# A change to a kernel

A Trainium2 kernel in raw Bass. Each change is traced through the code before it is run; then its result is given, and at the end why.

## The inputs

From the reference program:

~~~python
kernel_name = 'mk_adj_seq_d2_adj_256_977db7'
~~~

The reference program's inputs, by name, type and shape:

~~~text
x: float32 [64, 256, 256]
adj: int32 [64, 256, 256]
L0_gnn_Wq: float32 [256, 256]
L0_gnn_bq: float32 [256]
L0_gnn_Wk: float32 [256, 256]
L0_gnn_bk: float32 [256]
L0_gnn_Wv: float32 [4, 256, 256]
L0_gnn_bv: float32 [4, 256]
L0_gnn_Wo: float32 [256, 256]
L0_gnn_bo: float32 [256]
L0_gnn_W1: float32 [256, 1024]
L0_gnn_b1: float32 [1024]
L0_gnn_W2: float32 [1024, 256]
L0_gnn_b2: float32 [256]
L0_gnn_g1: float32 [256]
L0_gnn_beta1: float32 [256]
L0_gnn_g2: float32 [256]
L0_gnn_beta2: float32 [256]
L1_gnn_Wq: float32 [256, 256]
L1_gnn_Wk: float32 [256, 256]
L1_gnn_Wv: float32 [256, 256]
L1_gnn_Wffn: float32 [256, 512]
L1_gnn_g1: float32 [256]
L1_gnn_b1: float32 [256]
L1_gnn_g2: float32 [256]
L1_gnn_b2: float32 [256]
~~~

## The kernel

This version passes the check below. Parts that the changes do not touch are left out, as marked.

~~~python
from contextlib import ExitStack, nullcontext
import concourse.bass as bass
from concourse import mybir
ALU = mybir.AluOpType
ACT = mybir.ActivationFunctionType
F32 = mybir.dt.float32
F16 = mybir.dt.float16
BF16 = mybir.dt.bfloat16
I32 = mybir.dt.int32
AX_X = mybir.AxisListType.X
P = 128
B = 64
N = 256
D = 256
H = 8
DH = D // H
FF = 1024
DC = D // P
NT = N // P
HQ = P // DH
EPS = 1e-5
NEG = -9e15
ALPHA = 0.2
U = 8
def back(b, k):
    return b[0] + (b[1] - k) // U, (b[1] - k) % U
def number(b):
    return b[0] * U + b[1]
def exists(b):
    return not isinstance(b[0], int) or 0 <= number(b) < B
def count(b, per, n):
    return b[0] * (U * per) + (b[1] * per + n)
def uses(b, slots):
    return b[0] * (U // slots) + (b[1] // slots + 1)
def after(b, per, n):
    if isinstance(b[0], int) and number(b) < 0:
        return None
    return count(b, per, n)
# ... lines 39 to 41 left out
    part = dram[bass.ds(number(b), 1)]
# ... lines 43 to 53 left out
def attention_layer(nc, layer, x_in, x_out, adj, w, scr, consts, other_edges=None, general=False):
# ... lines 55 to 71 left out
    XB = 2 if first else U
# ... lines 73 to 76 left out
        AT = {"load": 0, "xh": 2, "xl": 2, "edges": 8, "q": 5, "q_hi": 6, "q_lo": 7, "k": 6, "k_hi": 7, "k_lo": 8,
              "store_qk": 9, "mask": 13, "res": 16, "S": 13, "resb": 24, "hs": 25, "turn": 26,
              "hh": 27, "hl": 28, "out": 29, "y": 30, "stats1": 34, "z": 36, "affine": 37, "store": 38}
        for n, at in enumerate((8, 9, 10, 11) if general else (8, 11)):
            AT.update({f"n{n}": at, f"nat{n}": at + 1, f"vh{n}": at + 2, f"vl{n}": at + 2})
    else:
        AT = {"load": 0, "xT": 3, "xT_hi": 4, "xT_lo": 5, "q": 6, "q_hi": 7, "q_lo": 8, "k": 7, "k_hi": 8, "k_lo": 9,
              "n0": 10, "n0_hi": 11, "n0_lo": 12,
              "store_qk": 10, "mask": 6, "S": 13, "hs": 26, "stats0": 27, "z1": 29, "turn": 30, "zt": 31, "hh": 33,
              "hl": 33, "out": 34, "y": 36, "stats1": 37, "res": 32, "z": 42, "affine": 42, "store": 44}
    MAX_LAG, EXP_LAG, TURN_LAG, LOW_LAG, VALUE_LAG = (0, 1, 2, 3, 4) if first else (1, 2, 3, 4, 5)
    use_name = [what if what != "n" else f"n{arg[0] * NHALF + arg[1]}" for what, arg in plan]
    STEPS_TAIL = AT["store"] // H
    def due(t, h, stage_name):
        at = AT[stage_name]
        b = back(t, at // H)
        return b if at % H == h and exists(b) else None
    def head_due(t, h, lag):
        k = (h - AT["S"] - lag) % H
        return back(t, (AT["S"] + lag + k - h) // H), k
    sems = []
    with ExitStack() as ctx:
        def sb(name, shape, dt):
            return ctx.enter_context(nc.sbuf_tensor(L + name, shape, dt))
        def psum(name, shape, dt=F32):
            return ctx.enter_context(nc.psum_tensor(L + name, shape, dt))
        def sem(name):
            sems.append(nc.alloc_semaphore(L + name))
            return sems[-1]
# ... lines 106 to 111 left out
        ident = sb("ident", [P, P], F32)
# ... lines 113 to 117 left out
        x_sb = sb("x_sb", [P, U, NT, D], F32)
        adj_sb = sb("adj_sb", [P, 2, NT, N], I32)
        xh = sb("xh", [P, XB, DC, N], F16)
        xl = sb("xl", [P, XB, DC, N], F16)
        qk = sb("qk", [P, 2, 4, DC * N], F16)
        stack = sb("stack", [P, 2, 2, HQ, DC * N], F16)
# ... lines 124 to 126 left out
        mask = sb("mask", [P, 2, masks, NT * N], F16) if first else sb("mask", [P, 2, NT * N], BF16)
# ... lines 128 to 130 left out
        prob = sb("prob", [P, 2, NT, N], F32)
# ... lines 132 to 134 left out
        rinv = sb("rinv", [P, NT, H], F32)
        hs = sb("hs", [P, 2, NT, D], F32)
        hh = sb("hh", [P, DC, N], F16)
        hl = sb("hl", [P, DC, N], F16)
        res = sb("res", [P, 2, NT, D], F32)
        resb = sb("resb", [P, 2, NT, D], F32)
        z1 = sb("z1", [P, NT, D], F32)
# ... lines 142 to 149 left out
        score = [psum(f"score{i}", [P, NT, N]) for i in range(2)]
        tprob = [psum(f"tprob{i}", [P, NT, N]) for i in range(2)]
        heads = psum("heads", [P, NT, D])
        proj = [psum(f"proj{i}", [P, 512]) for i in range(2)]
        back_bank = psum("back_bank", [P, 512])
# ... lines 155 to 160 left out
            ones = sb("ones", [P, P], F16)
# ... lines 162 to 166 left out
        x_loaded = [sem(f"x_loaded{i}") for i in range(U)]
# ... lines 168 to 170 left out
        stack_loaded = [sem(f"stack_loaded{i}") for i in range(2)]
# ... lines 172 to 175 left out
        proj_done = sem("proj_done")
# ... lines 177 to 180 left out
        scores_done = sem("scores_done")
        relu_done = sem("relu_done")
        max_done = sem("max_done")
        exp_done = sem("exp_done")
# ... lines 185 to 188 left out
        values_done = sem("values_done")
        rinv_ready = sem("rinv_ready")
        hs_ready = sem("hs_ready")
        hs_turned = sem("hs_turned")
        zt_ready = sem("zt_ready")
        hh_ready = sem("hh_ready")
        hl_ready = sem("hl_ready")
        out_done = sem("out_done")
        res_ready = sem("res_ready")
        y_ready = sem("y_ready")
# ... lines 199 to 202 left out
        z1_ready = sem("z1_ready")
        z_ready = sem("z_ready")
        affine = sem("affine")
# ... lines 206 to 220 left out
        def head_count(b, h, k=0):
            bb, hh_ = head_before(b, h, k)
            return after(bb, H, hh_ + 1)
# ... lines 224 to 500 left out
                    nc.gpsimd.tensor_tensor(s["root"][:], s["var"][:], minus_halves[:], ALU.pow).then_inc(root_chain[k], 1)
# ... lines 502 to 795 left out
def attention_first(nc, x_in, x_out, adj, w, scr, scr_m, consts, other_edges):
    PAIRS = H // 2
    L = "a_"
    MROWS = 2 * H
    SHIFT = 4096.0
    KQ = 3 * DH
    KS = KQ + 2
    RING = 4
    XS = 4
    AT = {"load": 0, "xh": 4, "xl": 5, "q": 7, "k": 9, "v0": 11, "v1": 13, "q_hi": 8, "k_hi": 10, "q_lo": 8, "k_lo": 10,
          "v0_out": 12, "v1_out": 14, "adj": 10, "store_qk": 11, "edges": 15, "S": 16, "max": 17, "mask": 22,
          "turn_max": 24, "m_hi": 25, "m_lo": 25, "store_m": 26, "ST": 29, "exp": 30, "masked": 31, "values": 34, "res": 36,
          "evac": 41, "turn_sum": 42, "rinv": 43, "spread": 44, "resb": 45, "norm": 46, "hh": 46, "hl": 47, "out": 48, "y": 49,
          "stats": 50, "z": 52, "affine": 53, "store": 54}
    STEPS_TAIL = AT["store"] // H
    def due(t, h, stage_name):
        at = AT[stage_name]
        b = back(t, at // H)
        return b if at % H == h and exists(b) else None
# ... lines 815 to 825 left out
        def sb(name, shape, dt):
            return ctx.enter_context(nc.sbuf_tensor(L + name, shape, dt))
        def psum(name, shape, dt=F32):
            return ctx.enter_context(nc.psum_tensor(L + name, shape, dt))
        def sem(name):
            sems.append(nc.alloc_semaphore(L + name))
            return sems[-1]
# ... lines 833 to 838 left out
        ident = sb("ident", [P, P], F32)
# ... lines 840 to 843 left out
        pick = sb("pick", [P, 2, DH], F32)
        minus_half = sb("minus_half", [P, 1], F32)
        ones = sb("ones", [P, P], F16)
        x_sb = sb("x_sb", [P, XS, NT, D], F32)
        adj_sb = sb("adj_sb", [P, 2, NT, N], I32)
        xh = sb("xh", [P, 2, DC, N], F16)
        xl = sb("xl", [P, 2, DC, N], F16)
        qk = sb("qk", [P, 2, 4, DC * N], F16)
        stack = sb("stack", [P, RING, 2, HQ, DC * N], F16)
        values = sb("values", [P, RING, NT, 2 * D], F32)
        mask = sb("mask", [P, 2, NT * N], F16)
        neg_max = sb("neg_max", [P, 2, P], F32)
        max_32 = sb("max_32", [MROWS, P], F32)
        max_rows = sb("max_rows", [MROWS, 2, 2, P], F16)
        prob = sb("prob", [P, PAIRS, 2, NT * N], F32)
        linked = sb("linked", [P, PAIRS, 2, NT * N], F32)
        sums_sb = sb("sums_sb", [P, N], F32)
        heads_sb = sb("heads_sb", [P, DC, N], F32)
        rinv = sb("rinv", [P, NT, DC, HQ], F32)
        rinv_wide = sb("rinv_wide", [P, NT, DC, HQ * DH], F32)
        heads_n = sb("heads_n", [P, DC, N], F32)
        hh = sb("hh", [P, DC, N], F16)
        hl = sb("hl", [P, DC, N], F16)
        res = sb("res", [P, 2, NT, D], F32)
# ... lines 868 to 880 left out
        score = psum("score", [P, 2, NT, N])
        score_t = psum("score_t", [P, 2, NT, N])
        heads_t = psum("heads_t", [P, DC, N])
        sums_t = psum("sums_t", [P, 512])
        proj = psum("proj", [P, 512])
        back_bank = psum("back_bank", [P, 512])
# ... lines 887 to 891 left out
        x_loaded = [sem(f"x_loaded{i}") for i in range(XS)]
# ... lines 893 to 895 left out
        stack_loaded = [sem(f"stack_loaded{i}") for i in range(RING)]
        max_stored = [sem(f"max_stored{i}") for i in range(2)]
        max_loaded = [sem(f"max_loaded{i}") for i in range(RING)]
# ... lines 899 to 901 left out
        proj_done = sem("proj_done")
        qk_high = sem("qk_high")
        qk_low = sem("qk_low")
        v_ready = sem("v_ready")
# ... lines 906 to 910 left out
        scores_done = sem("scores_done")
        max_done = sem("max_done")
        max_turned = sem("max_turned")
        max_out = sem("max_out")
        max_high = sem("max_high")
        max_low = sem("max_low")
        scores_t_done = sem("scores_t_done")
        exp_done = sem("exp_done")
        link_done = sem("link_done")
        values_done = sem("values_done")
        sums_out = sem("sums_out")
        heads_out = sem("heads_out")
        sums_turned = sem("sums_turned")
        rinv_ready = sem("rinv_ready")
# ... lines 925 to 927 left out
        hh_ready = sem("hh_ready")
        hl_ready = sem("hl_ready")
        out_done = sem("out_done")
        res_ready = sem("res_ready")
        y_ready = sem("y_ready")
# ... lines 933 to 936 left out
        z_ready = sem("z_ready")
# ... lines 938 to 1368 left out
def attention_second(nc, x_in, x_out, adj, adj_t, w, scr, scr_m, consts):
    L = "b_"
    MROWS = 2 * H
    SHIFT = 4096.0
    KQ = 3 * DH
    KS = KQ + 2
    RING = 4
# ... lines 1376 to 1387 stand in the diff
        b = back(t, at // H)
        return b if at % H == h and exists(b) else None
    def head_due(t, h, stage_name):
# ... lines 1391 to 1403 stand in the diff
    with ExitStack() as ctx:
        def sb(name, shape, dt):
            return ctx.enter_context(nc.sbuf_tensor(L + name, shape, dt))
        def psum(name, shape, dt=F32):
            return ctx.enter_context(nc.psum_tensor(L + name, shape, dt))
        def sem(name):
            sems.append(nc.alloc_semaphore(L + name))
            return sems[-1]
# ... lines 1412 to 1417 left out
        ident = sb("ident", [P, P], F32)
        far_ident = sb("far_ident", [P, P], BF16)
        ones = sb("ones", [P, P], F16)
        pick = sb("pick", [P, 2, DH], F32)
# ... lines 1422 to 1426 left out
        x_sb = sb("x_sb", [P, XS, NT, D], F32)
        adj_sb = sb("adj_sb", [P, 2, NT, N], I32)
        adjt_sb = sb("adjt_sb", [P, 2, NT, N], I32)
        xh = sb("xh", [P, XB, DC, N], F16)
        xl = sb("xl", [P, XB, DC, N], F16)
        qk = sb("qk", [P, 2, 4, DC * N], F16)
        stack = sb("stack", [P, RING, 2, HQ, DC * N], F16)
        values = sb("values", [P, RING, NT, D], F32)
        mask = sb("mask", [P, 2, NT, N], BF16)
        linked = sb("linked", [P, 2, NT, N], F16)
        any_link = sb("any_link", [P, 2, N], F16)
        far = sb("far", [P, RING, NT, N], BF16)
        junk = sb("junk", [P, 2, NT, N], BF16)
        neg_max = sb("neg_max", [P, 2, MROWS], F32)
        neg_some = sb("neg_some", [P, 2, MROWS], F32)
# ... lines 1442 to 1447 stand in the diff
        hs = sb("hs", [P, 2, NT, D], F32)
        z1 = sb("z1", [P, NT, D], F32)
        hh = sb("hh", [P, DC, N], F16)
        hl = sb("hl", [P, DC, N], F16)
        res = sb("res", [P, 2, NT, D], F32)
# ... lines 1453 to 1460 left out
        score = [psum(f"score{i}", [P, NT, N]) for i in range(2)]
        score_t = [psum(f"score_t{i}", [P, NT, N]) for i in range(2)]
        heads_t = psum("heads_t", [P, DC, N])
        sums_t = psum("sums_t", [P, 512])
        proj = psum("proj", [P, 512])
        back_bank = psum("back_bank", [P, 512])
# ... lines 1467 to 1485 left out
        qk_low = sem("qk_low")
        q_zeroed = sem("q_zeroed")
        v_ready = sem("v_ready")
        linked_ready = sem("linked_ready")
        counted = sem("counted")
        any_ready = sem("any_ready")
        far_ready = sem("far_ready")
        mask_ready = sem("mask_ready")
        scores_done = sem("scores_done")
        max_done = sem("max_done")
        some_done = sem("some_done")
        offset_done = sem("offset_done")
        max_turned = sem("max_turned")
        max_high = sem("max_high")
        max_low = sem("max_low")
        scores_t_done = sem("scores_t_done")
# ... lines 1502 to 1507 stand in the diff
        sums_turned = sem("sums_turned")
        rinv_ready = sem("rinv_ready")
        heads_turned = sem("heads_turned")
        hs_ready = sem("hs_ready")
        z1_ready = sem("z1_ready")
        z_turned = sem("z_turned")
        hh_ready = sem("hh_ready")
        hl_ready = sem("hl_ready")
        out_done = sem("out_done")
        y_ready = sem("y_ready")
# ... lines 1518 to 1521 left out
        z_ready = sem("z_ready")
        affine = sem("affine")
# ... lines 1524 to 1596 left out
        def _(act):
            act.dma_start(ident[:], consts["ident"]).then_inc(consts_in, 16)
            act.dma_start(vcol[:], w["vcol"]).then_inc(consts_in, 16)
            act.dma_start(vrow[:], w["vrow"].unsqueeze(0).to_broadcast([P, 3, D])).then_inc(consts_in, 16)
            for n, (dst, src) in enumerate(wlist):
                act.wait_ge(w_loaded[n], 16)
                if n == HEADS_W:
                    act.wait_ge(scaled, 1)
                nc.scalar.activation(dst[:, 0], stage[:, n], ACT.Copy).then_inc(split_h, 1)
# ... lines 1606 to 1626 stand in the diff
                        nc.scalar.activation(sums_sb[:], sums_t[:, 0:N], ACT.Copy).then_inc(sums_out, 1)
                        nc.scalar.activation(heads_sb[:], heads_t[:], ACT.Copy).then_inc(heads_out, 1)
                    for j, name in enumerate(("q", "k")):
                        if bp := due(t, h, name + "_hi"):
                            i = bp[1] % 2
                            act.wait_ge(proj_done, count(bp, 4, j + 2))
# ... lines 1633 to 1638 stand in the diff
                            act.wait_ge(out_done, n)
                        nc.scalar.activation(xh[:, bx[1]], proj[:],
# ... lines 1641 to 1647 stand in the diff
                        i = bg[1] % 2
                        act.wait_ge(root_chain[0], count(bg, ROOTS, ROOTS))
                        if (n := after(back(bg, 1), 1, 1)) is not None:
                            act.wait_ge(z_turned, n)
                        for tt in range(NT):
                            last = nc.scalar.activation(z1[:, tt], hs[:, i, tt], ACT.Identity, scale=nw[0]["root"][:, tt:tt + 1],
                                                        bias=shift[0][:, tt:tt + 1])
                        last.then_inc(z1_ready, 1)
# ... lines 1656 to 1671 left out
        def _(pool):
            pool.wait_ge(prep, PREP)
            def root(b, k, used):
                s = nw[k]
                pool.wait_ge(seed_chain[k], count(b, SEEDS, SEEDS))
                if (n := after(back(b, 1), 1, 1)) is not None:
                    pool.wait_ge(used, n)
                nc.gpsimd.tensor_tensor(s["root"][:], s["var"][:], minus_halves[:], ALU.pow).then_inc(root_chain[k], 1)
                pool.wait_ge(root_chain[k], count(b, ROOTS, 1))
# ... lines 1681 to 1697 stand in the diff
                        nc.gpsimd.tensor_tensor(z[:, i], z[:, i], vrow[:, 0:1].to_broadcast([P, NT, D]), ALU.mult).then_inc(affine, 1)
                        pool.wait_ge(affine, count(bz, AFF, 1))
                        if exists(back(bz, 2)):
                            pool.wait_ge(out_stored[i], uses(back(bz, 2), 2) * 16)
                        nc.gpsimd.tensor_tensor(z_out[:, i], z[:, i], vrow[:, 1:2].to_broadcast([P, NT, D]), ALU.add).then_inc(affine, 1)
                        pool.wait_ge(affine, count(bz, AFF, 2))
                        pool.wait_ge(res_loaded[i], uses(bz, 2) * 16)
                        nc.gpsimd.tensor_tensor(z_out[:, i], z_out[:, i], res[:, i], ALU.add).then_inc(affine, 1)
            run_steps(pool, step, STEPS_TAIL)
        @block.vector
        def _(dve):
# ... lines 1709 to 1732 left out
            def norm_stats(b, k, src, ready):
# ... lines 1734 to 1744 left out
                last.then_inc(mv_ready[k], 1)
                dve.wait_ge(mv_ready[k], count(b, 1, 1))
                nc.vector.tensor_scalar(s["var"][:], mv[k][:, :, 1], EPS, None, ALU.add).then_inc(seed_chain[k], 1)
# ... lines 1748 to 1753 stand in the diff
                        if (n := after(back(bg, 2), 1, 1)) is not None:
                            dve.wait_ge(z_ready, n)
                        nc.vector.tensor_tensor(y[:, i], back_bank[:].rearrange("p (t n) -> p t n", t=NT),
                                                out_row[:].unsqueeze(1).to_broadcast([P, NT, D]), ALU.add).then_inc(y_ready, 1)
                    if bv := due(t, h, "rinv"):
                        dve.wait_ge(sums_turned, count(bv, 1, 1))
                        if (n := after(back(bv, 1), 1, 1)) is not None:
# ... lines 1761 to 1773 stand in the diff
                        if exists(back(bm, -2)):
                            dve.wait_ge(counted, count(back(bm, -2), 1, 1))
                        if exists(back(bm, 2)):
                            dve.wait_ge(max_stored[i], uses(back(bm, 2), 2) * 16)
                        nc.vector.tensor_scalar(max_rows[:, i, 0], back_bank[0:MROWS, N:N + P], 1.0 / SHIFT, None, ALU.mult).then_inc(max_high, 1)
                        dve.wait_ge(max_high, count(bm, 1, 1))
                        nc.vector.scalar_tensor_tensor(out=max_rows[:, i, 1], in0=back_bank[0:MROWS, N:N + P], scalar=1.0 / SHIFT,
                                                       in1=max_rows[:, i, 0], op0=ALU.mult, op1=ALU.subtract).then_inc(max_low, 1)
# ... lines 1782 to 1807 left out
                    if bv := due(t, h, "hs"):
# ... lines 1809 to 1813 left out
                        nc.vector.tensor_tensor(hs[:, i].rearrange("p t (h d) -> p (t h) d", h=H),
                                                back_bank[:].rearrange("p (th d) -> p th d", d=DH),
                                                rinv[:].rearrange("p t c a -> p (t c a)").unsqueeze(2).to_broadcast([P, NT * H, DH]),
                                                ALU.mult).then_inc(hs_ready, 1)
                    if bx := due(t, h, "xl"):
                        r = bx[1]
                        dve.wait_ge(xh_ready, count(bx, 1, 1))
                        nc.vector.tensor_tensor(xl[:, r], proj[:].rearrange("p (c n) -> p c n", c=DC), xh[:, r], ALU.subtract).then_inc(xl_ready, 1)
                    for j, name in enumerate(("q", "k")):
                        if bp := due(t, h, name + "_lo"):
# ... lines 1824 to 1840 stand in the diff
                        if (n := after(back(ba, 2), 1, 1)) is not None:
                            dve.wait_ge(far_ready, n)
                        nc.vector.tensor_scalar(linked[:, i], adjt_sb[:, i], 0.0, None, ALU.is_gt).then_inc(linked_ready, 1)
                    if ba := due(t, h, "mask"):
                        i = ba[1] % 2
                        dve.wait_ge(adj_loaded[i], uses(ba, 2) * 16)
                        if (n := after(back(ba, 2), H, H)) is not None:
# ... lines 1848 to 1855 left out
        def _(pe):
            pe.wait_ge(w_loaded[HEADS_W], 16)
            pe.wait_ge(prep, 4)
            for d in range(DC):
                last = nc.tensor.matmul(back_bank[:, 0:D], shift_wide[:, d], stage[:, HEADS_W, d], start=d == 0, stop=d == DC - 1)
            last.then_inc(row_made, 1)
            pe.wait_ge(prep, PREP)
            def three(out, lhs_h, lhs_l, rhs_h, rhs_l, start, stop):
                nc.tensor.matmul(out, lhs_h, rhs_h, start=start, stop=False, skip_group_check=True)
                nc.tensor.matmul(out, lhs_h, rhs_l, start=False, stop=False, skip_group_check=True)
# ... lines 1866 to 1913 stand in the diff
                                pe.wait_ge(xl_ready, count(bp, 1, 1))
                            else:
                                pe.wait_ge(qk_low, count(bp, 2, 1))
                            ww = (wq, wk)[j]
                            r = bp[1]
                            for c in range(DC):
                                cols = slice(c * P, (c + 1) * P)
# ... lines 1921 to 1923 left out
                            last.then_inc(proj_done, 1)
                    if bp := due(t, h, "v"):
                        r = bp[1]
                        pe.wait_ge(qk_low, count(bp, 2, 2))
                        for tile in range(NT):
                            nodes = slice(tile * P, (tile + 1) * P)
                            for d in range(DC):
# ... lines 1931 to 1956 stand in the diff
                        for tt in range(NT):
                            nodes = slice(tt * P, (tt + 1) * P)
                            for d in range(DC):
                                three(back_bank[:, tt * D:(tt + 1) * D], xh[:, r, d, nodes], xl[:, r, d, nodes], wf[:, 0, d], wf[:, 1, d],
                                      tt == 0 and d == 0, False)
                    if bf := due(t, h, "out"):
                        for tt in range(NT):
                            nodes = slice(tt * P, (tt + 1) * P)
                            for d in range(DC):
# ... lines 1966 to 2015 stand in the diff
def feed_forward(nc, x_in, x_out, w, consts):
    G = 2
    PAIRS = B // G
    TOK = G * N
    TT = TOK // P
# ... lines 2021 to 2025 left out
        def sb(name, shape, dt):
            return ctx.enter_context(nc.sbuf_tensor("f_" + name, shape, dt))
        def psum(name, shape, dt=F32):
            return ctx.enter_context(nc.psum_tensor("f_" + name, shape, dt))
        def sem(name):
            return ctx.enter_context(nc.semaphore("f_" + name))
# ... lines 2032 to 2303 left out
~~~

## The check

Each version is built for the chip and then run in the instruction-level simulator with its race detector on. The run must end, and the outputs must be finite and agree with the reference within bounds. A version can fail by a data race, a semaphore race, a deadlock, NaN or inf, wrong values, a read of memory that it has not written, or a refusal by the build. The simulator fills memory that was never written with NaN and refuses most reads of bytes that still belong to an earlier tile.

## Change 1, to the kernel above

~~~diff
--- before.py
+++ after.py
@@ -1376,12 +1376,15 @@
     XB = U
     XS = 4
     SLOPE = 1.0 / ALPHA
-    HALVES = 4
-    AT = {"load": 4, "load_adj": 4, "xT": 8, "xh": 9, "xl": 9, "q": 10, "q_hi": 11, "q_lo": 11, "linked": 8, "k": 12, "k_hi": 13, "k_lo": 13,
-          "count": 9, "any": 9, "v": 14, "v_out": 15, "zero_q": 12, "far": 10, "store_qk": 13, "mask": 16, "S": 17, "max": 17,
-          "offset": 24, "turn_max": 25, "max_rows": 26, "store_m": 26, "ST": 28, "relu": 28, "add": 29, "exp": 29, "values": 33, "res": 45,
-          "evac": 40, "turn_sum": 40, "rinv": 41, "turn_heads": 43, "hs": 43, "stats0": 44, "z1": 45, "turn_z": 46, "hh": 46, "hl": 47,
-          "out_x": 47, "out": 48, "y": 49, "stats1": 50, "z": 52, "affine": 53, "store": 55}
+    PAIRS = H // 2
+    DIRECT = (3, 7)
+    CUT = tuple(h for h in range(H) if h not in DIRECT)
+    CUTS = len(CUT)
+    AT = {"load": 0, "load_adj": 2, "xT": 4, "xh": 5, "xl": 5, "linked": 6, "q": 6, "q_hi": 7, "q_lo": 7, "count": 7, "any": 7,
+          "k": 8, "far": 8, "zero_q": 8, "k_hi": 9, "k_lo": 9, "v": 10, "store_qk": 10, "v_out": 11, "mask": 12, "S": 16, "max": 17,
+          "offset": 24, "turn_max": 25, "max_rows": 26, "store_m": 26, "ST": 28, "relu": 29, "add": 29, "exp": 29, "cut": 30,
+          "halved": 31, "values": 35, "evac": 39, "turn_sum": 40, "turn_heads": 40, "rinv": 41, "hs": 41, "stats0": 41, "z1": 42,
+          "turn_z": 43, "hh": 43, "res": 43, "hl": 44, "out_x": 44, "out": 45, "y": 46, "stats1": 46, "z": 48, "affine": 49, "store": 51}
     STEPS_TAIL = AT["store"] // H
     def due(t, h, stage_name):
         at = AT[stage_name]
@@ -1391,13 +1394,15 @@
         k = (h - AT[stage_name]) % H
         b = back(t, (AT[stage_name] + k - h) // H)
         return (b, k) if exists(b) else None
-    def half_due(t, h, stage_name):
-        for k in range(HALVES):
-            at = AT[stage_name] + 2 * k
+    def part_due(t, h, stage_name, parts):
+        for k in range(parts):
+            at = AT[stage_name] + H // parts * k
             b = back(t, at // H)
             if at % H == h and exists(b):
                 return b, k
         return None
+    def cut_count(b, h):
+        return after(b, CUTS, CUT.index(h) + 1)
     def head_count(b, h, k=0):
         return after(b, H, h - k + 1) if h >= k else after(back(b, 1), H, h - k + H + 1)
     sems = []
@@ -1442,6 +1447,7 @@
         offset = sb("offset", [P, 2, P], F32)
         max_rows = sb("max_rows", [MROWS, 2, 2, P], F16)
         prob = sb("prob", [P, H, NT * N], F32)
+        half_sum = sb("half_sum", [P, H, N], F32)
         sums_sb = sb("sums_sb", [P, N], F32)
         heads_sb = sb("heads_sb", [P, DC, N], F32)
         rinv = sb("rinv", [P, NT, DC, HQ], F32)
@@ -1502,6 +1508,8 @@
         relu_done = sem("relu_done")
         added = sem("added")
         exp_done = sem("exp_done")
+        cut_done = sem("cut_done")
+        half_done = sem("half_done")
         values_done = sem("values_done")
         sums_out = sem("sums_out")
         heads_out = sem("heads_out")
@@ -1606,21 +1614,24 @@
             act.wait_ge(prep, PREP)
             def step(t):
                 for h in range(H):
+                    if one := head_due(t, h, "relu"):
+                        br, hr = one
+                        s = hr % 2
+                        act.wait_ge(scores_t_done, count(br, H, hr + 1))
+                        nc.scalar.activation(score_t[s][:], score_t[s][:], ACT.Relu, scale=SLOPE - 1.0).then_inc(relu_done, 1)
                     if one := head_due(t, h, "exp"):
                         be, he = one
                         s = he % 2
-                        act.wait_ge(added, head_count(be, he))
-                        if he % HQ == 0 and (n := after(back(be, 1), HALVES, 2 * (he // HQ) + 2)) is not None:
-                            act.wait_ge(values_done, n)
-                        nc.scalar.activation(prob[:, he], score_t[s][:].rearrange("p t n -> p (t n)"), ACT.Exp,
-                                             scale=ALPHA).then_inc(exp_done, 1)
-                    if one := head_due(t, h, "relu"):
-                        br, hr = one
-                        s = hr % 2
-                        act.wait_ge(scores_t_done, head_count(br, hr))
-                        nc.scalar.activation(score_t[s][:], score_t[s][:], ACT.Relu, scale=SLOPE - 1.0).then_inc(relu_done, 1)
+                        act.wait_ge(added, count(be, H, he + 1))
+                        if he in DIRECT:
+                            if (n := after(back(be, 1), 2, he // HQ + 1)) is not None:
+                                act.wait_ge(values_done, n)
+                            nc.scalar.activation(prob[:, he], score_t[s][:].rearrange("p t n -> p (t n)"), ACT.Exp,
+                                                 scale=ALPHA).then_inc(exp_done, 1)
+                        else:
+                            nc.scalar.activation(score_t[s][:], score_t[s][:], ACT.Exp, scale=ALPHA).then_inc(exp_done, 1)
                     if bv := due(t, h, "evac"):
-                        act.wait_ge(values_done, count(bv, HALVES, HALVES))
+                        act.wait_ge(values_done, count(bv, 2, 2))
                         if (n := after(back(bv, 1), 1, 1)) is not None:
                             act.wait_ge(sums_turned, n)
                             act.wait_ge(heads_turned, n)
@@ -1633,6 +1644,13 @@
                             if j == 0 and exists(back(bp, 2)):
                                 act.wait_ge(qk_stored[i], uses(back(bp, 2), 2) * 16)
                             nc.scalar.activation(qk[:, i, 2 * j], proj[:], ACT.Copy).then_inc(qk_high, 1)
+                    if ba := due(t, h, "any"):
+                        i = ba[1] % 2
+                        act.wait_ge(counted, count(ba, 1, 1))
+                        if exists(back(ba, 2)):
+                            act.wait_ge(q_zeroed, count(back(ba, 2), 1, 1))
+                            act.wait_ge(far_ready, count(back(ba, 2), 1, 1))
+                        nc.scalar.activation(any_link[:, i], back_bank[:, 0:N], ACT.Sign).then_inc(any_ready, 1)
                     if bx := due(t, h, "xh"):
                         act.wait_ge(proj_done, count(bx, 4, 1))
                         if (n := after(back(bx, XB), 1, 1)) is not None:
@@ -1641,7 +1659,7 @@
                                              ACT.Copy).then_inc(xh_ready, 1)
                     if bp := due(t, h, "v_out"):
                         act.wait_ge(proj_done, count(bp, 4, 4))
-                        if (n := after(back(bp, RING), HALVES, HALVES)) is not None:
+                        if (n := after(back(bp, RING), 2, 2)) is not None:
                             act.wait_ge(values_done, n)
                         nc.scalar.activation(values[:, bp[1] % RING].rearrange("p t n -> p (t n)"), proj[:], ACT.Copy).then_inc(v_ready, 1)
                     if bg := due(t, h, "z1"):
@@ -1681,17 +1699,37 @@
                 nc.gpsimd.tensor_tensor(shift[k][:], s["neg_mean"][:], s["root"][:], ALU.mult).then_inc(root_chain[k], 1)
             def step(t):
                 for h in range(H):
-                    if bg := due(t, h, "stats0"):
-                        root(bg, 0, z1_ready)
-                    if bg := due(t, h, "stats1"):
-                        root(bg, 1, z_ready)
+                    if bp := due(t, h, "zero_q"):
+                        i = bp[1] % 2
+                        pool.wait_ge(any_ready, count(bp, 1, 1))
+                        pool.wait_ge(qk_low, count(bp, 2, 1))
+                        parts = qk[:, i, 0:2].rearrange("p k (c n) -> p (k c) n", c=DC)
+                        nc.gpsimd.tensor_tensor(parts, parts, any_link[:, i].unsqueeze(1).to_broadcast([P, 2 * DC, N]),
+                                                ALU.mult).then_inc(q_zeroed, 1)
+                    if one := part_due(t, h, "halved", PAIRS):
+                        bv, k = one
+                        for he in (2 * k, 2 * k + 1):
+                            if he in DIRECT:
+                                pool.wait_ge(exp_done, count(bv, H, he + 1))
+                            else:
+                                pool.wait_ge(cut_done, cut_count(bv, he))
+                        if k % 2 == 0 and (n := after(back(bv, 1), 2, k // 2 + 1)) is not None:
+                            pool.wait_ge(values_done, n)
+                        pair = prob[:, 2 * k:2 * k + 2]
+                        nc.gpsimd.tensor_tensor(half_sum[:, 2 * k:2 * k + 2], pair[:, :, 0:N], pair[:, :, N:2 * N], ALU.add).then_inc(half_done, 1)
                     if ba := due(t, h, "far"):
                         i = ba[1] % 2
                         pool.wait_ge(any_ready, count(ba, 1, 1))
                         if (n := after(back(ba, RING), H, H)) is not None:
                             pool.wait_ge(added, n)
+                        if (n := after(back(ba, RING), CUTS, CUTS)) is not None:
+                            pool.wait_ge(cut_done, n)
                         nc.gpsimd.tensor_tensor(far[:, ba[1] % RING], any_link[:, i].unsqueeze(1).to_broadcast([P, NT, N]), linked[:, i],
                                                 ALU.subtract).then_inc(far_ready, 1)
+                    if bg := due(t, h, "stats0"):
+                        root(bg, 0, z1_ready)
+                    if bg := due(t, h, "stats1"):
+                        root(bg, 1, z_ready)
                     if bz := due(t, h, "affine"):
                         i = bz[1] % 2
                         pool.wait_ge(z_ready, count(bz, 1, 1))
@@ -1748,6 +1786,19 @@
                 nc.vector.tensor_scalar(s["neg_mean"][:], mv[k][:, :, 0], -1.0, None, ALU.mult).then_inc(seed_chain[k], 1)
             def step(t):
                 for h in range(H):
+                    if (one := head_due(t, h, "cut")) and one[1] in CUT:
+                        be, he = one
+                        dve.wait_ge(exp_done, count(be, H, he + 1))
+                        if he == CUT[0]:
+                            dve.wait_ge(far_ready, count(be, 1, 1))
+                        if he in (CUT[0], CUT[CUTS // 2]) and (n := after(back(be, 1), 2, he // HQ + 1)) is not None:
+                            dve.wait_ge(values_done, n)
+                        nc.vector.scalar_tensor_tensor(out=prob[:, he].rearrange("p (t n) -> p t n", t=NT), in0=far[:, be[1] % RING], scalar=0.5,
+                                                       in1=score_t[he % 2][:], op0=ALU.is_lt, op1=ALU.min).then_inc(cut_done, 1)
+                    if bf := due(t, h, "hl"):
+                        dve.wait_ge(hh_ready, count(bf, 1, 1))
+                        nc.vector.tensor_tensor(hl[:].rearrange("p c n -> p (c n)"), back_bank[:], hh[:].rearrange("p c n -> p (c n)"),
+                                                ALU.subtract).then_inc(hl_ready, 1)
                     if bg := due(t, h, "y"):
                         i = bg[1] % 2
                         dve.wait_ge(out_done, count(bg, 1, 1))
@@ -1761,13 +1812,6 @@
                             dve.wait_ge(hs_ready, n)
                         nc.vector.reciprocal(rinv[:].rearrange("p t c a -> p t a c"),
                                              sums_t[:, N:2 * N].rearrange("p (t a r) -> p t a r", t=NT, a=HQ)[:, :, :, 0:DC]).then_inc(rinv_ready, 1)
-                    if ba := due(t, h, "any"):
-                        i = ba[1] % 2
-                        dve.wait_ge(counted, count(ba, 1, 1))
-                        if exists(back(ba, 2)):
-                            dve.wait_ge(max_turned, count(back(ba, 2), 1, 1))
-                            dve.wait_ge(far_ready, count(back(ba, 2), 1, 1))
-                        nc.vector.tensor_scalar(any_link[:, i], back_bank[:, 0:N], 1.0, None, ALU.min).then_inc(any_ready, 1)
                     if bm := due(t, h, "max_rows"):
                         i = bm[1] % 2
                         dve.wait_ge(max_turned, count(bm, 1, 1))
@@ -1824,17 +1868,6 @@
                             i = bp[1] % 2
                             dve.wait_ge(qk_high, count(bp, 2, j + 1))
                             nc.vector.tensor_tensor(qk[:, i, 2 * j + 1], proj[:], qk[:, i, 2 * j], ALU.subtract).then_inc(qk_low, 1)
-                    if bf := due(t, h, "hl"):
-                        dve.wait_ge(hh_ready, count(bf, 1, 1))
-                        nc.vector.tensor_tensor(hl[:].rearrange("p c n -> p (c n)"), back_bank[:], hh[:].rearrange("p c n -> p (c n)"),
-                                                ALU.subtract).then_inc(hl_ready, 1)
-                    if bp := due(t, h, "zero_q"):
-                        i = bp[1] % 2
-                        dve.wait_ge(any_ready, count(bp, 1, 1))
-                        dve.wait_ge(qk_low, count(bp, 2, 1))
-                        parts = qk[:, i, 0:2].rearrange("p k (c n) -> p (k c) n", c=DC)
-                        nc.vector.tensor_tensor(parts, parts, any_link[:, i].unsqueeze(1).to_broadcast([P, 2 * DC, N]),
-                                                ALU.mult).then_inc(q_zeroed, 1)
                     if ba := due(t, h, "linked"):
                         i = ba[1] % 2
                         dve.wait_ge(adjt_loaded[i], uses(ba, 2) * 16)
@@ -1866,48 +1899,26 @@
                 return nc.tensor.matmul(out, lhs_l, rhs_h, start=False, stop=stop, skip_group_check=True)
             def step(t):
                 for h in range(H):
-                    if one := head_due(t, h, "add"):
-                        be, he = one
-                        r4, s, a, c = be[1] % RING, he % 2, he % HQ, he // HQ
-                        pe.wait_ge(relu_done, head_count(be, he))
-                        if he == 0:
-                            pe.wait_ge(max_loaded[r4], uses(be, RING) * 16)
-                            pe.wait_ge(far_ready, count(be, 1, 1))
-                        nc.tensor.matmul(score_t[s][:].rearrange("p t n -> p (t n)"), far_ident[:], far[:, r4].rearrange("p t n -> p (t n)"),
-                                         start=False, stop=False, skip_group_check=True)
+                    if one := part_due(t, h, "values", 2):
+                        bv, c = one
+                        r4 = bv[1] % RING
+                        if DIRECT:
+                            pe.wait_ge(exp_done, count(bv, H, HQ * (c + 1)))
+                        pe.wait_ge(cut_done, count(bv, CUTS, CUTS // 2 * (c + 1)))
+                        if c == 0:
+                            pe.wait_ge(v_ready, count(bv, 1, 1))
+                            if (n := after(back(bv, 1), 1, 1)) is not None:
+                                pe.wait_ge(heads_out, n)
+                                pe.wait_ge(rinv_ready, n)
                         for jt in range(NT):
-                            last = nc.tensor.matmul(score_t[s][:, jt], stack[0:KS, r4, 1, a, c * N + jt * P:c * N + (jt + 1) * P],
-                                                    stack[0:KS, r4, 0, a, c * N:(c + 1) * N], start=False, stop=True, skip_group_check=True)
-                        last.then_inc(added, 1)
-                    if one := head_due(t, h, "ST"):
-                        be, he = one
-                        r4, s, a, c = be[1] % RING, he % 2, he % HQ, he // HQ
-                        if (n := head_count(be, he, 2)) is not None:
-                            pe.wait_ge(exp_done, n)
-                        for jt in range(NT):
-                            last = nc.tensor.matmul(score_t[s][:, jt], stack[0:KQ, r4, 1, a, c * N + jt * P:c * N + (jt + 1) * P],
-                                                    stack[0:KQ, r4, 0, a, c * N:(c + 1) * N], start=jt == 0, stop=False, skip_group_check=True)
-                        last.then_inc(scores_t_done, 1)
-                    if one := head_due(t, h, "S"):
-                        bs, hs_ = one
-                        r4, s, a, c = bs[1] % RING, hs_ % 2, hs_ % HQ, hs_ // HQ
-                        if hs_ == 0:
-                            pe.wait_ge(stack_loaded[r4], uses(bs, RING) * LOADS)
-                        if (n := head_count(bs, hs_, 2)) is not None:
-                            pe.wait_ge(max_done, n)
-                        for it in range(NT):
-                            last = nc.tensor.matmul(score[s][:, it], stack[0:KQ, r4, 0, a, c * N + it * P:c * N + (it + 1) * P],
-                                                    stack[0:KQ, r4, 1, a, c * N:(c + 1) * N], start=True, stop=True)
-                        last.then_inc(scores_done, 1)
-                    if bx := due(t, h, "xT"):
-                        pe.wait_ge(x_loaded[bx[1] % XS], uses(bx, XS) * 16)
-                        if (n := after(back(bx, 1), 1, 1)) is not None:
-                            pe.wait_ge(v_ready, n)
-                        for c in range(DC):
-                            for tt in range(NT):
-                                last = nc.tensor.transpose(proj[:, c * N + tt * P:c * N + (tt + 1) * P],
-                                                           x_sb[:, bx[1] % XS, tt, c * P:(c + 1) * P], ident[:])
-                        last.then_inc(proj_done, 1)
+                            for a in range(HQ):
+                                he = HQ * c + a
+                                nc.tensor.matmul(heads_t[DH * a:DH * (a + 1), c], values[:, r4, jt, he * DH:(he + 1) * DH],
+                                                 prob[:, he, jt * N:(jt + 1) * N], start=jt == 0, stop=jt == 1)
+                        pe.wait_ge(half_done, count(bv, PAIRS, 2 * c + 2))
+                        for a in range(HQ):
+                            last = nc.tensor.matmul(sums_t[DH * a:DH * (a + 1), 0:N], pick[:, c], half_sum[:, HQ * c + a], start=c == 0, stop=c == 1)
+                        last.then_inc(values_done, 1)
                     for j, name in enumerate(("q", "k")):
                         if bp := due(t, h, name):
                             if j == 0:
@@ -1931,26 +1942,50 @@
                                 last = three(proj[:, tile * D:(tile + 1) * D], xh[:, r, d, nodes], xl[:, r, d, nodes], wn[:, 0, d], wn[:, 1, d],
                                              d == 0, d == DC - 1)
                         last.then_inc(proj_done, 1)
-                    if bv := due(t, h, "turn_heads"):
-                        pe.wait_ge(heads_out, count(bv, 1, 1))
-                        if exists(back(bv, -4)):
-                            pe.wait_ge(any_ready, count(back(bv, -4), 1, 1))
-                        if exists(back(bv, -2)):
-                            pe.wait_ge(max_low, count(back(bv, -2), 1, 1))
-                        elif (n := after(back(bv, 1), 1, 1)) is not None:
-                            pe.wait_ge(y_ready, n)
-                        for it in range(NT):
-                            for c in range(DC):
-                                last = nc.tensor.transpose(back_bank[:, it * D + c * P:it * D + (c + 1) * P],
-                                                           heads_sb[:, c, it * P:(it + 1) * P], ident[:])
-                        last.then_inc(heads_turned, 1)
+                    if bx := due(t, h, "xT"):
+                        pe.wait_ge(x_loaded[bx[1] % XS], uses(bx, XS) * 16)
+                        if (n := after(back(bx, 1), 1, 1)) is not None:
+                            pe.wait_ge(v_ready, n)
+                        for c in range(DC):
+                            for tt in range(NT):
+                                last = nc.tensor.transpose(proj[:, c * N + tt * P:c * N + (tt + 1) * P],
+                                                           x_sb[:, bx[1] % XS, tt, c * P:(c + 1) * P], ident[:])
+                        last.then_inc(proj_done, 1)
                     if bg := due(t, h, "turn_z"):
                         pe.wait_ge(hs_ready, count(bg, 1, 1))
                         pe.wait_ge(z1_ready, count(bg, 1, 1))
+                        if exists(back(bg, -2)):
+                            pe.wait_ge(max_low, count(back(bg, -2), 1, 1))
                         for c in range(DC):
                             for tt in range(NT):
                                 last = nc.tensor.transpose(back_bank[:, c * N + tt * P:c * N + (tt + 1) * P], z1[:, tt, c * P:(c + 1) * P], ident[:])
                         last.then_inc(z_turned, 1)
+                    if one := head_due(t, h, "add"):
+                        be, he = one
+                        r4, s, a, c = be[1] % RING, he % 2, he % HQ, he // HQ
+                        pe.wait_ge(relu_done, count(be, H, he + 1))
+                        if he == 0:
+                            pe.wait_ge(max_loaded[r4], uses(be, RING) * 16)
+                        if he in DIRECT:
+                            if he == DIRECT[0]:
+                                pe.wait_ge(far_ready, count(be, 1, 1))
+                            nc.tensor.matmul(score_t[s][:].rearrange("p t n -> p (t n)"), far_ident[:], far[:, r4].rearrange("p t n -> p (t n)"),
+                                             start=False, stop=False, skip_group_check=True)
+                        for jt in range(NT):
+                            last = nc.tensor.matmul(score_t[s][:, jt], stack[0:KS, r4, 1, a, c * N + jt * P:c * N + (jt + 1) * P],
+                                                    stack[0:KS, r4, 0, a, c * N:(c + 1) * N], start=False, stop=True, skip_group_check=True)
+                        last.then_inc(added, 1)
+                    if one := head_due(t, h, "S"):
+                        bs, hs_ = one
+                        r4, s, a, c = bs[1] % RING, hs_ % 2, hs_ % HQ, hs_ // HQ
+                        if hs_ == 0:
+                            pe.wait_ge(stack_loaded[r4], uses(bs, RING) * LOADS)
+                        if (n := count(bs, H, hs_ - 1) if hs_ >= 2 else after(back(bs, 1), H, hs_ + H - 1)) is not None:
+                            pe.wait_ge(max_done, n)
+                        for it in range(NT):
+                            last = nc.tensor.matmul(score[s][:, it], stack[0:KQ, r4, 0, a, c * N + it * P:c * N + (it + 1) * P],
+                                                    stack[0:KQ, r4, 1, a, c * N:(c + 1) * N], start=True, stop=True)
+                        last.then_inc(scores_done, 1)
                     if bf := due(t, h, "out_x"):
                         r = bf[1]
                         pe.wait_ge(hl_ready, count(bf, 1, 1))
@@ -1966,50 +2001,50 @@
                                 last = three(back_bank[:, tt * D:(tt + 1) * D], hh[:, d, nodes], hl[:, d, nodes], wo[:, 0, d], wo[:, 1, d],
                                              False, tt == NT - 1 and d == DC - 1)
                         last.then_inc(out_done, 1)
-                    bm, bc = due(t, h, "turn_max"), due(t, h, "count")
-                    if bm:
-                        pe.wait_ge(offset_done, count(bm, 1, 1))
-                        if (n := after(back(bm, 3), 1, 1)) is not None:
-                            pe.wait_ge(y_ready, n)
-                        if (n := after(back(bm, 1), 1, 1)) is not None:
-                            pe.wait_ge(max_low, n)
-                        if exists(back(bm, -1)):
-                            pe.wait_ge(any_ready, count(back(bm, -1), 1, 1))
-                        nc.tensor.transpose(back_bank[:, N:N + P], offset[:, bm[1] % 2], ident[:]).then_inc(max_turned, 1)
-                    if bc:
-                        i = bc[1] % 2
-                        pe.wait_ge(linked_ready, count(bc, 1, 1))
-                        if (n := after(back(bc, 1), 1, 1)) is not None:
-                            pe.wait_ge(any_ready, n)
-                        for jt in range(NT):
-                            last = nc.tensor.matmul(back_bank[:, 0:N], ones[:], linked[:, i, jt], start=jt == 0, stop=jt == NT - 1)
-                        last.then_inc(counted, 1)
-                    if half := half_due(t, h, "values"):
-                        bv, k = half
-                        c, jt = k // 2, k % 2
-                        r4 = bv[1] % RING
-                        pe.wait_ge(exp_done, count(bv, H, HQ * (c + 1)))
-                        if k == 0:
-                            pe.wait_ge(v_ready, count(bv, 1, 1))
-                            if (n := after(back(bv, 1), 1, 1)) is not None:
-                                pe.wait_ge(heads_out, n)
-                                pe.wait_ge(rinv_ready, n)
-                        cols = slice(jt * N, (jt + 1) * N)
-                        for term in range(2):
-                            for a in range(HQ):
-                                he = HQ * c + a
-                                part = slice(DH * a, DH * (a + 1))
-                                if term:
-                                    last = nc.tensor.matmul(sums_t[part, 0:N], pick[:, c], prob[:, he, cols], start=k == 0, stop=k == 3)
-                                else:
-                                    nc.tensor.matmul(heads_t[part, c], values[:, r4, jt, he * DH:(he + 1) * DH], prob[:, he, cols],
-                                                     start=jt == 0, stop=jt == 1)
-                        last.then_inc(values_done, 1)
                     if bv := due(t, h, "turn_sum"):
                         pe.wait_ge(sums_out, count(bv, 1, 1))
                         for it in range(NT):
                             last = nc.tensor.transpose(sums_t[:, N + it * P:N + (it + 1) * P], sums_sb[:, it * P:(it + 1) * P], ident[:])
                         last.then_inc(sums_turned, 1)
+                    if bv := due(t, h, "turn_heads"):
+                        pe.wait_ge(heads_out, count(bv, 1, 1))
+                        if exists(back(bv, -4)):
+                            pe.wait_ge(any_ready, count(back(bv, -4), 1, 1))
+                        elif (n := after(back(bv, 1), 1, 1)) is not None:
+                            pe.wait_ge(y_ready, n)
+                        for it in range(NT):
+                            for c in range(DC):
+                                last = nc.tensor.transpose(back_bank[:, it * D + c * P:it * D + (c + 1) * P],
+                                                           heads_sb[:, c, it * P:(it + 1) * P], ident[:])
+                        last.then_inc(heads_turned, 1)
+                    if bm := due(t, h, "turn_max"):
+                        pe.wait_ge(offset_done, count(bm, 1, 1))
+                        if (n := after(back(bm, 2), 1, 1)) is not None:
+                            pe.wait_ge(hs_ready, n)
+                        nc.tensor.transpose(back_bank[:, N:N + P], offset[:, bm[1] % 2], ident[:]).then_inc(max_turned, 1)
+                    if bc := due(t, h, "count"):
+                        i = bc[1] % 2
+                        pe.wait_ge(linked_ready, count(bc, 1, 1))
+                        if (n := after(back(bc, 5), 1, 1)) is not None:
+                            pe.wait_ge(y_ready, n)
+                        elif (n := after(back(bc, 3), 1, 1)) is not None:
+                            pe.wait_ge(max_low, n)
+                        for jt in range(NT):
+                            last = nc.tensor.matmul(back_bank[:, 0:N], ones[:], linked[:, i, jt], start=jt == 0, stop=jt == NT - 1)
+                        last.then_inc(counted, 1)
+                    if one := head_due(t, h, "ST"):
+                        be, he = one
+                        r4, s, a, c = be[1] % RING, he % 2, he % HQ, he // HQ
+                        bq, hq = (be, he - 2) if he >= 2 else (back(be, 1), he + H - 2)
+                        if exists(bq):
+                            if hq in DIRECT:
+                                pe.wait_ge(exp_done, count(bq, H, hq + 1))
+                            else:
+                                pe.wait_ge(cut_done, cut_count(bq, hq))
+                        for jt in range(NT):
+                            last = nc.tensor.matmul(score_t[s][:, jt], stack[0:KQ, r4, 1, a, c * N + jt * P:c * N + (jt + 1) * P],
+                                                    stack[0:KQ, r4, 0, a, c * N:(c + 1) * N], start=jt == 0, stop=False, skip_group_check=True)
+                        last.then_inc(scores_t_done, 1)
             run_steps(pe, step, STEPS_TAIL)
     nc.clear_and_free_semaphores(sems)
     nc.all_engine_barrier()
~~~

### Trace

1. Hunks in order.
 - `AT` is retimed; `CUT` is (0,1,2,4,5,6), `DIRECT` is (3,7); `part_due` and `cut_count` are new.
 - `half_sum` [P,8,256] F32 is added, with `cut_done` and `half_done`.
 - ACT: relu precedes exp, cut heads exponentiate in place in `score_t`, and `any` arrives as `Sign`. The `values_done` counts become 2 per batch.
 - Pool gains `zero_q` and `halved`; `far` gains a `cut_done` wait.
 - DVE gains `cut`, `hl` moves up, and `any` and `zero_q` leave, with the `max_turned` wait.
 - PE is reordered: `values` in two parts, `far` added only for direct heads, new waits on `back_bank` users. `turn_max` loses y_ready, max_low and any_ready; `count` loses any_ready.

2. Operands. `scalar_tensor_tensor` reads `far` (SBUF) and `score_t` (PSUM), so one tensor input is in PSUM. The Trainium skill's PSUM page allows VectorE at most one. Pool touches `qk`, `any_link`, `prob`, `half_sum`, `far`, all SBUF. `half_sum` adds 8 KiB; the named buffers come to roughly 165 KiB, far from the limit.

3. Does the cut preserve values? far=1 gives is_lt 0, and min(0, exp) is 0. far=0 gives 1, and min(1, exp) is exp when the maximum has been subtracted. An unlinked column has any=0 and far=0, so it stays uniform. `Sign` of a count gives 0 or 1. Values close.

4. Score ring. Head he of batch 0: ST in slot 28+he, relu, add and exp in 29+he, cut in 30+he. ACT issues relu(he), then exp(he) waits `added`; PE's add waits `relu_done`. ST(2), slot 30, waits cut_done 1, produced in slot 30 from exp(0). ST(5) waits exp_done 4 for head 3. ST(0) of batch 1 waits cut_done 6 for head 6; ST(1) waits exp_done 8. No cycle.

5. `prob` and `half_sum`. Halved k runs in slots 31, 33, 35, 37; k=1 needs cut_done 3 and exp_done 4. Values c=0 in slot 35 waits exp_done 4, cut_done 3, half_done 2; c=1 in slot 39 waits 8, 6, 4. Batch 1 cut(0) waits values_done 1, and cut(4) waits 2, since `CUT[3]` is 4. Head 3 and head 7 wait 1 and 2. Halved k=0 and k=2 wait 1 and 2. All overwrites are ordered.

6. Accumulation. `sums_t` starts at c=0 (slot 35) and ends at c=1 (39). The flag clearing by `turn_sum` falls in 32 or 40, outside that interval. In `heads_t`, jt=0 starts and jt=1 stops before the next c. The bits hold.

7. `any_link`: any(b) waits `q_zeroed` and `far_ready` of b-2, its printed readers. `far`: all `added` and `cut_done` of b-4. `linked` waits far_ready(b-2), which follows the count's reads. These close.

8. `back_bank`, steady frame: turn_heads slot 0, turn_max 1, turn_z 3, out_x 4, out 5, count 7. turn_heads(b) waits any_ready(b+4), the read just before it. turn_max(b) waits hs_ready(b-2), the heads read just before it. turn_z waits hs_ready and max_low(b+2). out_x waits hl_ready, count(b) waits y_ready(b-5). The last frames use y_ready(b-1) in turn_heads. Steady and tail close.

9. First trips: count(1), slot 15, overwrites what any(0) reads in slot 7, and its any_ready wait is gone. PE v(0), slot 10, waits qk_low 2, which comes from ACT's k_hi(0) in slot 9, queued behind any(0). The PSUM page calls ScalarE's queue strict FIFO, so this closes. count(3) waits max_low(0).

10. Is turn_max(1), slot 33, ordered after any(3), slot 31? Add head 4 in slot 33 stands earlier on PE and waits relu_done 5, an ACT increment behind any(3). That closes.

11. Is turn_max(0), slot 25, ordered after any(2), slot 23? turn_heads(-2) does not exist, and `after(back(bm, 2), 1, 1)` is None. Only offset_done(0) remains. On PE between count(2) and turn_max(0) stand k(2) and S(1) heads 0 and 1. k(2) waits qk_low for q, fed by q_hi(2), which ACT issues before any(2). S(1) waits stack_loaded for batch 1 and max_done of batch 0. None needs any(2). zero_q(2) and far(2) wait for any(2) but feed nothing of batch 0. The block computing `offset` is left out; the printed lines give no path.

12. What overlaps? any(2) reads `back_bank[:, 0:N]` on ACT while turn_max(0) may write `back_bank[:, N:N + P]` on PE. Both occupy one 2 KiB bank and the same quadrants. The PSUM page says ScalarE and TensorE on one bank and quadrant collide even at disjoint columns. The removed line `pe.wait_ge(any_ready, count(back(bm, -1), 1, 1))` formerly stood beside this write. max_rows(0) then reads the bank on DVE under counted(2), which does not await any(2) either.

13. `hs` and `stats0` now share slot 41; the DVE position of `stats0` is in lines left out, so that order cannot be decided.

14. Forecast: values, ring counts and steady ordering hold. The open fault is the prologue bank conflict between any(2) and turn_max(0), possible rather than certain, because turn_max(0) ordinarily comes well later through the max chain. A bank conflict report is the likeliest failure, with a pass close behind.

Verdict before the run: it fails with a data race (chance of passing: 48 in 100).

### Result

The version failed with a data race.

~~~text
PsumBankConflict: PSUM bank conflict (core 0): PE WRITE(b_back_bank) and the earlier Activation READ(b_back_bank) both use PSUM bank 7, partitions 0-31, and nothing orders them: the earlier instruction is Activation instruction #1954 and engine PE is only synchronized with Activation instructions through #1953.
Prior Instruction I-37833 : ACT Activation wait:S[b_far_ready]>=1 out=[dt.float16@b_any_link_set:[[512, 128], [1, 256]]] in=[dt.float32@b_back_bank_set:[[512, 128], [1, 256]], 0, 1, 0] func=ActivationFunctionType.Sign  update:S[b_any_ready]++1
Current Instruction I-43894 :  PE Matmult wait:S[b_offset_done]>=1 out=[dt.float32@b_back_bank_set+256:[[512, 128], [1, 128]]] in=[dt.float32@b_ident_set:[[128, 128], [1, 128]], dt.float32@b_offset_set:[[256, 128], [1, 128]]] start_tensor_calc=True stop_tensor_calc=True is_transpose=True tile_size=(128, 128) tile_position=(0, 0)  update:S[b_max_turned]++1
~~~

## Trying a fix

Step 12 found this pair, and step 11 its missing order: the `far_ready` count of 1 marks Activation #1954 as any(2), and the `offset_done` count of 1 marks the PE write as turn_max(0). The repair must supply `any_ready` of batch b+2 before `turn_max`.

~~~diff
--- before.py
+++ after.py
@@ -2020,4 +2020,6 @@
                     if bm := due(t, h, "turn_max"):
                         pe.wait_ge(offset_done, count(bm, 1, 1))
+                        if exists(back(bm, -2)):
+                            pe.wait_ge(any_ready, count(back(bm, -2), 1, 1))
                         if (n := after(back(bm, 2), 1, 1)) is not None:
                             pe.wait_ge(hs_ready, n)
~~~

any(b+2) stands in slot 8b+23 and turn_max(b) in slot 8b+25, so the wait names an earlier reader and adds no cycle in slot order. max_rows(b) and count(b+3) inherit the order through `max_turned` and `max_low`. For the last two batches no such reader exists. The main remaining risk is the left-out position of `stats0` beside `hs` in slot 41, where a deadlock could have stayed hidden; a pass is still the likelier result. Chance of passing: 77 in 100.

The patched version passed the check.

The run bears out the missing order, and the reported pair no longer conflicts; the patched version was not run on a chip. The patch cures the fault and keeps the whole change. It gives up the overlap of turn_max(0) with any(2). Elsewhere its wait repeats an order already there: from batch 2 on because turn_heads of batch b-2 stands earlier on PE and waits for the same `any_ready`, for batch 1 as in step 10. The try named `max_low` as the way by which count(b+3) inherits the order; that wait is used only for count(3) and count(4). From batch 5 on `count` waits for `y_ready` instead, and it inherits the order by standing behind turn_max(b) on PE. The forecast's worry over the left-out `stats0` was a guess, and no deadlock appeared.

## Why change 1 failed

In the earlier kernel count(2) followed turn_max(0) on PE in slot 25, and `any` itself waited for `max_turned` of two batches back. So any(2) came after that write, and `turn_max` had to await only the `any` of the next batch. The change moved the read ahead of the write and removed these waits.

The deciding rule, in both the message and the Trainium skill's PSUM page, is that different engines must be ordered per bank and quadrant, even on disjoint columns. On a chip an overlap in time raises PSUM_COLLISION and can corrupt data; not run.

The trace in hindsight. The forecast before the first run was right. Steps 11 and 12 decided it: they named any(2) against turn_max(0) and followed k(2) only as far as q_hi(2).
Step 2 is false: "the named buffers come to roughly 165 KiB"; the printed `attention_second` allocations come to about 134 KiB, and others are left out, so no total can be formed.
Step 14 is false in "possible rather than certain" for this check: the message rests on the missing order, not on the timing.
Step 11 relied partly on the left-out `offset` block; the message settles that it gives no order. Step 13 rested on left-out lines; the patched version leaves `stats0` alone and passes, so the check finds no fault there.

To carry over. When stages sharing a PSUM bank are retimed and their waits replaced by one on an earlier batch, evaluate that wait for the first batches, where it may be None, and check that some chain of waits and queue order still covers the last access by every other engine to the same quadrants of the bank, at other columns too.
